# A change to a kernel

A Trainium2 kernel in raw Bass. Each change is traced through the code before it is run; then its result is given, and at the end why.

## The inputs

From the reference program:

~~~python
kernel_name = 'mk_conv_attn_hybrid_d4_conv_nhwc128_r4_fb3479'
~~~

The reference program's inputs, by name, type and shape:

~~~text
x: float32 [4, 16, 16, 32]
L0_conv_w_qkv: float32 [32, 96]
L0_conv_b_qkv: float32 [96]
L0_conv_w_dw: float32 [96, 1, 3, 3]
L0_conv_b_dw: float32 [96]
L0_conv_pconv_off_w: float32 [4, 8, 8, 3, 3]
L0_conv_w_off: float32 [4, 18, 32]
L0_conv_b_off: float32 [4, 18]
L0_conv_pconv_mask_w: float32 [8, 8, 3, 3]
L0_conv_w_mask: float32 [9, 32]
L0_conv_b_mask: float32 [9]
L0_conv_w_proj: float32 [32, 32]
L0_conv_b_proj: float32 [32]
L1_conv_reduction_kernel: float32 [32, 4]
L1_conv_attention_kernel: float32 [4, 4]
L1_conv_conv_kernels: float32 [4, 3, 3, 32, 32]
L1_conv_bias: float32 [4, 32]
L1_conv_bn_scale: float32 [32]
L1_conv_bn_bias: float32 [32]
L1_conv_bn_mean: float32 [32]
L1_conv_bn_var: float32 [32]
L2_attn_Wq: float32 [32, 32]
L2_attn_Wk: float32 [32, 32]
L2_attn_Wv: float32 [32, 32]
L2_ffn_router_w: float32 [32, 8]
L2_ffn_router_b: float32 [8]
L2_ffn_expert_w: float32 [8, 32, 32]
L2_ffn_expert_b: float32 [8, 32]
L3_attn_mask: bool [4, 1024]
L3_attn_wq_w: float32 [512, 32]
L3_attn_wq_b: float32 [512]
L3_attn_wk_w: float32 [512, 32]
L3_attn_wk_b: float32 [512]
L3_attn_wv_w: float32 [512, 32]
L3_attn_wv_b: float32 [512]
L3_attn_dense_w: float32 [32, 512]
L3_attn_dense_b: float32 [32]
L3_ffn_sigma: float32 [16]
L3_ffn_phi: float32 [1024, 16]
L3_ffn_M_u: float32 [4, 3, 32, 32]
L3_ffn_M_phi_plus: float32 [4, 16, 32, 32]
L3_ffn_M_phi_minus: float32 [4, 16, 32, 32]
L3_ffn_log_weights: float32 [4]
L3_ffn_gumbel: float32 [4]
~~~

## The kernel

This version passes the check below. Parts that the changes do not touch are left out, as marked.

~~~python
from contextlib import ExitStack
import concourse.bass as bass
from concourse import mybir
F32 = mybir.dt.float32
BF16 = mybir.dt.bfloat16
ALU = mybir.AluOpType
ACT = mybir.ActivationFunctionType
AX = mybir.AxisListType
P = 128
B, H, W, C = 4, 16, 16, 32
N = H * W
NH = N // P
T = B * NH
# ... lines 14 to 20 left out
NHEAD, D = 16, 32
HG = NHEAD * D // P
NF = 16
KU = 3
NSC = 4
STU = 2 * NF * D + KU * D
# ... lines 27 to 29 left out
BANK = 512
CST = (("ident", P), ("bmask", B), ("base", NH * 2 * J), ("boff", NOFF), ("pidx", 2), ("cs", 2 * NH),
# ... lines 32 to 34 left out
FRONT = (("wqkv", 3 * P), ("wdw", 27), ("bqkv", 3), ("bdw", 3), ("select", P), ("bmask8", B))
# ... lines 36 to 41 left out
XT = P + 1
LAGS = P + XT
PARITY = 2 * 3 * (P // 2)
TURN = (("cs_out", N), ("expand", NHEAD * D))
NPART = 3 * NHEAD
def width(block):
    return sum(n for _, n in block)
def columns(tensor, block):
    out, at = {}, 0
# ... lines 51 to 54 left out
class Steps:
    def __init__(self, semaphore, names):
        self.sem, self.names, self.said = semaphore, names.split(), 0
        assert len(set(self.names)) == len(self.names)
    def __getitem__(self, name):
        return self.names.index(name) + 1
    def step(self, name):
        assert self.names[self.said] == name, (self.names[self.said], name)
        self.said += 1
        return 1
def hybrid(nc, x_ch, cst_d, front_d, pw_d, l1_d, attk_d, l2_d, moe_d, moeb_d, l3w_d, l3b_d, l3_d, turn_d, sigma_d, stu_d, toep_d, parity_d, out, DBG=()):
    with ExitStack() as ctx:
        def sb(name, shape, dt=F32):
            return ctx.enter_context(nc.sbuf_tensor(name, shape, dt))
        def sem(name):
            return ctx.enter_context(nc.semaphore(name))
# ... lines 71 to 90 left out
        c, f, p1, p2, p3 = columns(cst, CST), columns(front, FRONT), columns(l1, L1), columns(l2, L2), columns(l3, L3)
        ident = c["ident"]
        identb = sb("identb", [P, P], BF16)
# ... lines 94 to 97 left out
        var_eps = sb("var_eps", [P, T])
        rstd = sb("rstd", [P, T])
# ... lines 100 to 115 left out
        arena = sb("arena", [P, 15296])
# ... lines 117 to 138 left out
        lsum = sb("lsum", [P, T])
        lneg = sb("lneg", [P, T])
        lvar = sb("lvar", [P, T])
        ln = sb("ln", [P, T * C])
# ... lines 143 to 168 left out
        ar_v, toep = arena[:, 8192:8192 + KU * N], arena[:, 8960:8960 + NF * LAGS + XT]
        att_ch, y1, x2, ctx_n, qc, kc, vt, ln_ch, x4d, x5p = (
# ... lines 171 to 182 left out
        turns = columns(late[:, 3072:3072 + width(TURN)], TURN)
# ... lines 184 to 187 left out
        den_ch, oc = late[0:32, 6912:6912 + T * P], late[0:2 * D, 7936:7936 + T * P]
# ... lines 189 to 192 left out
        parity = late3[:, 2608:2608 + PARITY]
        x3t, x4t, x5t, x6t = (late3[:, 1024 + i * N:1024 + (i + 1) * N] for i in range(4))
        lcen, lsq = comp[:, 0:T * C], comp[:, T * C:2 * T * C]
# ... lines 196 to 198 left out
        parts, stack1, stack2 = indexb[:, 0:1024], indexb[:, 1024:2048], indexb[:, 2048:3072]
        wmix_bd, rgt = late2[:, 2816:2816 + K2 * P], late2[:, 3968:3968 + T * E * E]
        ps = ctx.enter_context(nc.psum_tensor("ps", [P, 8, BANK], F32))
        d_x, d_cst, d_front, d_pw, d_l1, d_l2, d_moe, d_l3, d_stu, d_toep, d_parity, d_late, d_out = (
            sem("loaded_" + n) for n in ("x", "cst", "front", "pw", "l1", "l2", "moe", "l3", "stu", "toep", "parity", "late", "out"))
        v0 = Steps(sem("vector_front"), "identb neg1 pos1 base stats moments eps xg comp0 comp1 "
                   + " ".join(f"q{t}" for t in range(K2)) + " s20 s21 s30 s31 "
                   + " ".join(f"k{t} v{t}" for t in range(K2))
                   + " pos gate clamp near0 near1 near index rest0 rest1 rest2 rest3 low0 low1 low2 low3"
                   + " away hat0a hat0 gate1 sigmoid maskx hatm w4")
        a0 = Steps(sem("scalar_front"), "q k v s00 s01 s10 s11 qtok high0 high1 high2 high3 mid0 mid1 mid2 mid3"
                   " sigexp hat1a hat1")
        t0 = Steps(sem("tensor_front"), "comp q k v select offsets qtok table0 table1 table2 table3")
# ... lines 212 to 218 stand in the diff
        s_gp = sem("samples_in_psum")
        s_ge = sem("samples_copied")
        s_un = sem("unit_gathered")
        s_pk = sem("keys_product")
        s_pv = sem("values_product")
        s_px = sem("attention_exp")
        def unit_steps(u):
# ... lines 226 to 235 left out
        v1 = Steps(sem("vector_units"), " ".join(n for u in range(T + 3) for n in unit_steps(u)) + " inv att")
        t2 = Steps(sem("tensor_conv"), "attT proj poolred katt conv x2T")
        a2 = Steps(sem("scalar_conv"), "attT poolred kexp y1")
        v2 = Steps(sem("vector_conv"), "x1 stats moments eps xpad pool poolbd kmax kneg kinv katt mix0 mix1 mix2 mix3"
                   " mixbd0 mixbd1 mixbd2 bmix bsum binv bcent bshift x2 x2t")
        LN = "sum cen sq var eps ln "
        STACK = "ph pr pl s1b s2b "
        v3 = Steps(sem("vector_attn"), LN + "kc score0 " + " ".join(f"score{b + 1} first{b} second{b} neg{b}" for b in range(B - 1))
                   + f" first{B - 1} second{B - 1} neg{B - 1} sinv pt1 pt3 ctx x3")
        a3 = Steps(sem("scalar_attn"), "lnT qc vt " + " ".join(f"exp{b} exp{B + b}" for b in range(B)) + " pt0 pt2")
        t3 = Steps(sem("tensor_attn"), "lnT qc kc vt score0 score1 score2 score3 pt0 pt1 pt2 pt3 pv")
        v4 = Steps(sem("vector_moe"), LN + STACK + "rlog rgt req reqlt rsum rank rmax rsub chosen esel esum einv gated y ynorm x4")
        a4 = Steps(sem("scalar_moe"), "pm pd s1a s2a experts rexp")
        t4 = Steps(sem("tensor_moe"), "st0 st1 experts")
        v5 = Steps(sem("vector_linear"), LN + "cs0 cs1 " + STACK
# ... lines 251 to 270 stand in the diff
        q_mid = q_flat[:, W + 1:W + 1 + N]
        q_st = q_stack.rearrange("p (s y x) -> p s y x", s=2, y=H)
        xp = x1_pad[:].rearrange("p (y x) -> p y x", y=HP)
        kvv = kv[:].rearrange("p (j n) -> p j n", j=2)
        tabv = table[:].rearrange("p (q r s k d) -> p q r s k d", q=2, r=3, s=B * G, k=4)
        ohv = onehot[:].rearrange("p (u q j n) -> p u q j n", u=2, q=2, j=J)
        ixb = indexb[:].rearrange("p (u j n) -> p u j n", u=2, j=J)
        gv = gath.rearrange("p (r s d) -> p r s d", r=2, s=NH * J)
        tok = lambda ap: ap.rearrange("p (t c) -> p t c", t=T)
        tokhb = lambda ap: ap.rearrange("p (h b c) -> p h b c", b=B, h=NH)
        vcv = vcs.rearrange("p (t g n) -> p t g n", t=T, g=HG)
        fqv = fq.rearrange("p (g h b n) -> p g h b n", g=HG, h=NH, b=B)
        mcv = mcs.rearrange("p (g b s e) -> p g b s e", g=HG, b=B, s=2)
# ... lines 284 to 289 stand in the diff
        arv = ar_v.rearrange("p (i t e) -> p i t e", i=KU, t=T)
        AR_BANK = 4
        SELECTED = ((2, 0, NF * D), (3, NF * D, NF * D), (AR_BANK, 2 * NF * D, KU * D))
        WB = (0, 1, 6, 7)
        BROWS = slice(2 * C, 2 * C + 3)
        GRP = NH * J // 8
        def rep(ap, n):
            return ap.unsqueeze(len(ap.shape)).broadcast_to(list(ap.shape) + [n])
# ... lines 298 to 313 left out
        def shifted_queries(copy, r, s):
            tap = AROUND[4 * s + r]
            dy, dx = tap // 3 - 1, tap % 3 - 1
            rows, at = slice(r * C, (r + 1) * C), (dy + 1) * W + dx + 1
            cols = slice(max(0, -dx), W - max(0, dx))
# ... lines 319 to 332 left out
        def _(sp):
# ... lines 334 to 348 left out
            sp.dma_start(parity, parity_d).then_inc(d_parity, 16)
            sp.wait_ge(t5.sem, t5["kv3"])
            sp.dma_start(toep, toep_d).then_inc(d_toep, 16)
            sp.wait_ge(v6.sem, v6["x6"])
# ... lines 353 to 355 left out
        def _(pool_e):
            nc.gpsimd.memset(qkv_pad[:], 0.0).then_inc(g0.sem, g0.step("qkvpad"))
            nc.gpsimd.memset(q_flat[:], 0.0).then_inc(g0.sem, g0.step("qpad"))
            nc.gpsimd.memset(q_stack, 0.0).then_inc(g0.sem, g0.step("stackpad"))
            nc.gpsimd.memset(kv[:], 0.0).then_inc(g0.sem, g0.step("kvpad"))
            nc.gpsimd.memset(x1_pad[:], 0.0).then_inc(g0.sem, g0.step("xpad"))
            def power(out_ap, in_ap, exponent, name):
                nc.gpsimd.tensor_tensor(out=out_ap, in0=in_ap, in1=exponent, op=ALU.pow).then_inc(g0.sem, g0.step(name))
            pool_e.wait_ge(d_cst, 16)
            pool_e.wait_ge(v0.sem, v0["eps"])
            power(rstd[:, 0:1], var_eps[:, 0:1], c["neghalf"][:, 0:1], "rstd0")
            pool_e.wait_ge(d_l1, 32)
            nc.gpsimd.tensor_scalar(bn_var_eps[:], p1["bnvar"], 1e-5, None, ALU.add).then_inc(g0.sem, g0.step("bnvar"))
            pool_e.wait_ge(g0.sem, g0["bnvar"])
            power(bn_inv[:], bn_var_eps[:], c["neghalf"][:, 0:1], "bninv")
            pool_e.wait_ge(d_stu, 32)
            power(sig4[:], stu_sig[:], c["quarter"], "sigma")
            pool_e.wait_ge(v0.sem, v0["w4"])
            pool_e.wait_ge(a0.sem, a0["hat1"])
            for u in range(max(POOL_K, POOL_V + 1)):
                if u < POOL_K:
                    pool_e.wait_ge(s_ge, groups(u))
                    if u:
                        pool_e.wait_ge(v1.sem, v1[f"dots{u - 1}"])
                    keys_product(nc.gpsimd, u).then_inc(s_pk, 1)
                if 1 <= u <= POOL_V:
                    pool_e.wait_ge(v1.sem, v1[f"w4p{u - 1}"])
                    values_product(nc.gpsimd, u - 1).then_inc(s_pv, 1)
            def minus(out_ap, in_ap, part, name, after):
                steps, before = after
                pool_e.wait_ge(steps.sem, steps[before])
                nc.gpsimd.tensor_tensor(out=out_ap, in0=in_ap, in1=part, op=ALU.subtract).then_inc(gw.sem, gw.step(name))
            LROWS = slice(3 * C, P)
            pool_e.wait_ge(v2.sem, v2["eps"])
            power(rstd[:, 0:1], var_eps[:, 0:1], c["neghalf"][:, 0:1], "rstd1")
            pool_e.wait_ge(aw.sem, aw["mhi"])
            minus(moe[:], moe[:], moe_w1[:], "mres", (g0, "rstd1"))
            pool_e.wait_ge(aw.sem, aw["mbh"])
            minus(moeb[BROWS, :], moeb[BROWS, :], bias_hi("m"), "mbres", (gw, "mres"))
            pool_e.wait_ge(aw.sem, aw["lhi"])
            minus(l3w[:], l3w[:], w1, "lres", (gw, "mbres"))
            pool_e.wait_ge(aw.sem, aw["lbh"])
            minus(l3b[BROWS, :], l3b[BROWS, :], bias_hi("l"), "lbres", (gw, "lres"))
            pool_e.wait_ge(aw.sem, aw["mmid"])
            minus(moe_w1[LROWS, :], moe[LROWS, :], moe_w2[LROWS, :], "mlow", (gw, "lbres"))
            pool_e.wait_ge(aw.sem, aw["mbm"])
            minus(moe_w2[BROWS, :], moeb[BROWS, :], bias_mid("m"), "mblow", (gw, "mlow"))
            pool_e.wait_ge(aw.sem, aw["lmid"])
# ... lines 404 to 412 stand in the diff
                    mk = msel[:, 0:2 * NF * D].rearrange("p (m k e) -> p m k e", m=2, k=NF)
                    nc.gpsimd.tensor_tensor(out=mk, in0=mk, in1=rep(sig4[:].unsqueeze(1).broadcast_to([P, 2, NF]), D),
                                            op=ALU.mult).then_inc(g0.sem, g0.step("sm"))
                    pool_e.wait_ge(t3.sem, t3["pv"])
                    pool_e.wait_ge(g0.sem, g0["sm"])
                    nc.gpsimd.memset(stack2[BROWS, :], 1.0).then_inc(g0.sem, g0.step("ones"))
                if v is v4:
                    pool_e.wait_ge(a4.sem, a4["experts"])
                    pool_e.wait_ge(v4.sem, v4["esel"])
                    nc.gpsimd.tensor_tensor(out=tce(gated[:, NV * E * C:]),
                                            in0=experts.rearrange("p (t e c) -> p t c e", e=E, c=C),
                                            in1=chosen[:].rearrange("p (t e) -> p t e", e=E)[:, NV:].unsqueeze(2)
                                            .broadcast_to([P, T - NV, C, E]), op=ALU.mult).then_inc(g0.sem, g0.step("gated"))
                    pool_e.wait_ge(aw.sem, aw["shi"])
                    minus(msel[:], msel[:], stu_w1, "sres", (g0, "gated"))
# ... lines 428 to 433 stand in the diff
            def copy(out_ap, in_ap, steps, name, scale=1.0):
                nc.scalar.activation(out_ap, in_ap, ACT.Copy, scale=scale).then_inc(steps.sem, steps.step(name))
            act.wait_ge(g0.sem, g0["qkvpad"])
            act.wait_ge(d_front, 16)
            for j, (name, src) in enumerate((("q", ps[:, 0, 0:N]), ("k", ps[:, 0, N:2 * N]), ("v", ps[:, 1, 0:N]))):
                if j == 0:
                    act.wait_ge(t0.sem, t0["v"])
                nc.scalar.activation(qkvp[:, j, 1:1 + H, 1:1 + W], img(src), ACT.Identity, bias=f["bqkv"][:, j:j + 1])\
                    .then_inc(a0.sem, a0.step(name))
            act.wait_ge(g0.sem, g0["stackpad"])
# ... lines 444 to 475 left out
            def unit_exp(u):
                act.wait_ge(v1.sem, v1[f"peak{u}"])
                at = (u % NH * B + u // NH) * G
# ... lines 479 to 486 left out
            nc.scalar.activation(hat1, away, ACT.Abs, bias=neg1[:]).then_inc(a0.sem, a0.step("hat1a"))
            act.wait_ge(a0.sem, a0["hat1a"])
            nc.scalar.activation(hats.rearrange("p (n z) -> p n z", z=2)[:, :, 1], hat1, ACT.Relu,
                                 bias=pos1[:], scale=-1.0).then_inc(a0.sem, a0.step("hat1"))
# ... lines 491 to 513 left out
            for r, bank in enumerate(WB):
                at = lambda ap: ap.rearrange("p (g r e) -> p g r e", g=HG, r=4)[:, :, r, :]
# ... lines 516 to 545 left out
            for n, w in (("m", moe_w2[:]), ("l", w2)):
                act.wait_ge(gw.sem, gw[n + "blow"])
                two = slice(2 * C, 2 * C + 2)
# ... lines 549 to 559 left out
            pr = prob.rearrange("p (b k) -> p b k", b=B)
            for b, h in ((b, h) for b in range(B) for h in range(NH)):
                t = h * B + b
                if h == 0:
                    act.wait_ge(v3.sem, v3[f"neg{b}"])
# ... lines 565 to 570 left out
            def stacked(v, a, t, bias=True):
                act.wait_ge(v.sem, v["pr"])
                copy(partv[:, :, 1, :], tok(lsq), a, "pm")
                copy(partv[:, :, 3, :], partv[:, :, 0, :], a, "pd")
                act.wait_ge(t.sem, t["st0"])
                copy(stack1[:, 0:BANK], psb[0][:, 0:BANK], a, "s1a")
                if bias:
                    copy(stack2[0:2 * C, 0:BANK], psb[0][0:2 * C, 0:BANK], a, "s2a")
            stacked(v4, a4, t4)
            act.wait_ge(v4.sem, v4["rlog"])
            copy(experts.rearrange("p (t n) -> p t n", t=T - NV), ps[:, NV:, 0:E * C], a4, "experts")
            act.wait_ge(v4.sem, v4["rsub"])
            nc.scalar.activation(rexp[:], rexp[:], ACT.Exp).then_inc(a4.sem, a4.step("rexp"))
            act.wait_ge(g0.sem, g0["sm"])
# ... lines 585 to 587 left out
            for t in range(T):
                h = t // B
                act.wait_ge(t5.sem, t5[f"k{t}"])
                nc.scalar.activation(fk[:, t * BANK:(t + 1) * BANK], ps[:, 2 * t % 8, :], ACT.Exp, bias=neg1[:])\
                    .then_inc(a5.sem, a5.step(f"ek{t}"))
                act.wait_ge(t5.sem, t5[f"v{t}"])
                copy(vcv[:, t, :, 0:P], ps[:, (2 * t + 1) % 8, :].rearrange("p (g n) -> p g n", g=HG), a5, f"vc{t}",
                     c["cs"][:, 2 * h:2 * h + 1])
            def act_copy(out_ap, in_ap):
                return nc.scalar.activation(out_ap, in_ap, ACT.Copy)
            for i in range(8):
                act.wait_ge(t5.sem, t5[f"q{i}"])
                nc.scalar.activation(fq[:, i * BANK:(i + 1) * BANK], ps[:, i % 4, :], ACT.Exp, bias=neg1[:])\
                    .then_inc(a5.sem, a5.step(f"eq{i}"))
                if i in (1, 5):
                    act.wait_ge(t5.sem, t5[f"kv{i // 2}"])
                    keys_sums(act_copy, i // 2)
                    heads_products(act_copy, i // 2).then_inc(a5.sem, a5.step(f"kv{i // 2}"))
            act.wait_ge(gw.sem, gw["sres"])
            copy(stu_w2, msel[:], aw, "smid")
            for half in range(2):
                act.wait_ge(t5.sem, t5[f"den{half}"])
                copy(den_ch[:, half * BANK:(half + 1) * BANK], ps[0:32, half, :], a5, f"dc{half}")
# ... lines 611 to 624 stand in the diff
            def layernorm(src, v, pool_step):
                X = tok(src)
                nv.reduce_sum(lsum[:], X, axis=AX.X).then_inc(v.sem, v.step("sum"))
                dve.wait_ge(v.sem, v["sum"])
                nv.scalar_tensor_tensor(out=tok(lcen), in0=rep(lsum[:], C), scalar=-1.0 / C, in1=X,
                                        op0=ALU.mult, op1=ALU.add).then_inc(v.sem, v.step("cen"))
                dve.wait_ge(v.sem, v["cen"])
                nv.tensor_tensor(out=lsq, in0=lcen, in1=lcen, op=ALU.mult).then_inc(v.sem, v.step("sq"))
                dve.wait_ge(v.sem, v["sq"])
                nv.reduce_sum(lvar[:], tok(lsq), axis=AX.X).then_inc(v.sem, v.step("var"))
                dve.wait_ge(v.sem, v["var"])
                nv.tensor_scalar(var_eps[:], lvar[:], 1.0 / C, 1e-5, ALU.mult, ALU.add).then_inc(v.sem, v.step("eps"))
                dve.wait_ge(g0.sem, g0[pool_step])
                nv.tensor_tensor(out=tok(ln[:]), in0=tok(lcen), in1=rep(rstd[:], C), op=ALU.mult)\
                    .then_inc(v.sem, v.step("ln"))
            def stacked(v, a, t, bias=True):
                dve.wait_ge(v.sem, v["ln"])
                nv.tensor_copy(partv[:, :, 0, :], tok(ln[:])).then_inc(v.sem, v.step("ph"))
                dve.wait_ge(v.sem, v["ph"])
                nv.tensor_tensor(out=tok(lsq), in0=tok(ln[:]), in1=partv[:, :, 0, :], op=ALU.subtract)\
                    .then_inc(v.sem, v.step("pr"))
                dve.wait_ge(a.sem, a["pm"])
                nv.tensor_tensor(out=partv[:, :, 2, :], in0=tok(lsq), in1=partv[:, :, 1, :], op=ALU.subtract)\
                    .then_inc(v.sem, v.step("pl"))
                dve.wait_ge(t.sem, t["st1"])
                nv.tensor_copy(stack1[:, BANK:], psb[1][:, 0:BANK]).then_inc(v.sem, v.step("s1b"))
                if bias:
                    nv.tensor_copy(stack2[0:2 * C, BANK:], psb[1][0:2 * C, 0:BANK]).then_inc(v.sem, v.step("s2b"))
            def moments_of(src, v):
# ... lines 654 to 657 left out
                nv.tensor_scalar(var_eps[:, 0:1], moments[:, 1:2], 1e-5, None, ALU.add).then_inc(v.sem, v.step("eps"))
            dve.wait_ge(d_cst, 16)
            nv.tensor_copy(identb[:], ident).then_inc(v0.sem, v0.step("identb"))
# ... lines 661 to 668 left out
            dve.wait_ge(g0.sem, g0["rstd0"])
# ... lines 670 to 891 left out
            for i in range(3):
                taps = slice(3 * i, 3 * i + 3)
# ... lines 894 to 939 left out
            dve.wait_ge(t3.sem, t3["pv"])
# ... lines 941 to 964 left out
            nv.reduce_max(rmax[:], te(rlog[:]), axis=AX.X).then_inc(v4.sem, v4.step("rmax"))
            dve.wait_ge(v4.sem, v4["rmax"])
            nv.tensor_tensor(out=te(rexp[:]), in0=te(rlog[:]), in1=rep(rmax[:], E), op=ALU.subtract)\
                .then_inc(v4.sem, v4.step("rsub"))
            nv.tensor_scalar(chosen[:], rank[:], 2.0, None, ALU.is_lt).then_inc(v4.sem, v4.step("chosen"))
            dve.wait_ge(v4.sem, v4["chosen"])
            dve.wait_ge(a4.sem, a4["rexp"])
            nv.tensor_tensor(out=chosen[:], in0=chosen[:], in1=rexp[:], op=ALU.mult).then_inc(v4.sem, v4.step("esel"))
            dve.wait_ge(v4.sem, v4["esel"])
            nv.reduce_sum(rsum[:], te(chosen[:]), axis=AX.X).then_inc(v4.sem, v4.step("esum"))
            dve.wait_ge(v4.sem, v4["esum"])
            nv.reciprocal(rsum[:], rsum[:]).then_inc(v4.sem, v4.step("einv"))
            dve.wait_ge(v4.sem, v4["einv"])
            nv.tensor_tensor(out=tce(gated[:, 0:NV * E * C]),
                             in0=ps[:, 0:NV, 0:E * C].rearrange("p t (e c) -> p t c e", e=E),
                             in1=te(chosen[:])[:, 0:NV].unsqueeze(2).broadcast_to([P, NV, C, E]), op=ALU.mult)\
                .then_inc(v4.sem, v4.step("gated"))
            dve.wait_ge(g0.sem, g0["gated"])
            dve.wait_ge(v4.sem, v4["gated"])
            nv.reduce_sum(lsq, gated.rearrange("p (n e) -> p n e", e=E), axis=AX.X).then_inc(v4.sem, v4.step("y"))
            dve.wait_ge(v4.sem, v4["y"])
            nv.tensor_tensor(out=tok(lsq), in0=tok(lsq), in1=rep(rsum[:], C), op=ALU.mult)\
                .then_inc(v4.sem, v4.step("ynorm"))
            dve.wait_ge(v4.sem, v4["ynorm"])
            nv.tensor_tensor(out=x4t, in0=x3t, in1=lsq, op=ALU.add).then_inc(v4.sem, v4.step("x4"))
            dve.wait_ge(v4.sem, v4["x4"])
# ... lines 991 to 996 left out
            for t in range(T):
# ... lines 998 to 1003 left out
                nv.tensor_scalar(vcv[:, t, :, P:2 * P], ps[:, (2 * t + 1) % 8, :].rearrange("p (g n) -> p g n", g=HG),
                                 c["cs"][:, 2 * h + 1:2 * h + 2], None, ALU.mult).then_inc(v5.sem, v5.step(f"vs{t}"))
            for i in range(8):
                blk = slice(i * BANK, (i + 1) * BANK)
# ... lines 1008 to 1010 left out
                if i in (3, 7):
                    dve.wait_ge(t5.sem, t5[f"kv{i // 2}"])
                    keys_sums(nv.tensor_copy, i // 2).then_inc(v5.sem, v5.step(f"ks{i // 2}"))
                if i == 3:
                    heads_products(nv.tensor_copy, 1).then_inc(v5.sem, v5.step("kv1"))
            dve.wait_ge(v5.sem, v5["ks3"])
            dve.wait_ge(a5.sem, a5["kv2"])
            nv.tensor_tensor(out=ks_bd.rearrange("p (g n h) -> p g n h", g=HG, h=NHEAD),
                             in0=rep(ks_sb[:].rearrange("p (g n) -> p g n", g=HG), NHEAD),
# ... lines 1020 to 1026 stand in the diff
                dn = dv.rearrange("p (b h) n -> p b h n", h=NH)
                dp = den_p[:, half * 4 * NPART:(half + 1) * 4 * NPART].rearrange("p (t r n) -> p t r n", t=4, r=3)
                dt = ps[:, DB[half], 0:4 * 2 * NHEAD].rearrange("p (b h s n) -> p b h s n", b=2, h=NH, s=2)
                dve.wait_ge(t5.sem, t5[f"denT{half}"])
                for h in range(NH):
                    nv.tensor_scalar(dn[:, :, h, :], dt[:, :, h, 0, :], c["cs"][:, 2 * h:2 * h + 1], 1e-5, ALU.mult, ALU.add)\
                        .then_inc(v5.sem, v5.step(f"cos{half}{h}"))
                for h in range(NH):
                    dve.wait_ge(v5.sem, v5[f"cos{half}{h}"])
                    nv.scalar_tensor_tensor(out=dn[:, :, h, :], in0=dt[:, :, h, 1, :], scalar=c["cs"][:, 2 * h + 1:2 * h + 2],
                                            in1=dn[:, :, h, :], op0=ALU.mult, op1=ALU.add)\
# ... lines 1038 to 1041 left out
                for part, name, less in ((0, f"dh{half}", f"dr{half}"), (1, f"dm{half}", f"ds{half}")):
                    nv.tensor_copy(dp[:, :, part, :], dv).then_inc(v5.sem, v5.step(name))
                    dve.wait_ge(v5.sem, v5[name])
                    nv.tensor_tensor(out=dv, in0=dv, in1=dp[:, :, part, :], op=ALU.subtract).then_inc(v5.sem, v5.step(less))
                    dve.wait_ge(v5.sem, v5[less])
                nv.tensor_copy(dp[:, :, 2, :], dv).then_inc(v5.sem, v5.step(f"dl{half}"))
            for i in range(8):
                half, hg = i // HG, i % HG
                q = fqv[:, hg, :, 2 * half:2 * half + 2, :].rearrange("p h b n -> p b h n")
# ... lines 1051 to 1076 stand in the diff
                nv.scalar_tensor_tensor(out=x6t[:, cols], in0=ps[:, 4, cols], scalar=window[:, parity_of:parity_of + 1],
                                        in1=x5p[:, cols], op0=ALU.mult, op1=ALU.add)\
                    .then_inc(v6.sem, v6.step(("x6a", "x6")[parity_of]))
        @block.tensor
        def _(pe):
            def mm(out_ap, lhsT, rhs, start=True, stop=True):
                return nc.tensor.matmul(out_ap, lhsT, rhs, start=start, stop=stop)
            pe.wait_ge(d_pw, 16)
            for i in range(3):
                ins = mm(ps[:, 6, i * NOFF:(i + 1) * NOFF], pw[:, i * P:(i + 1) * P], pw[:, 3 * P:])
# ... lines 1087 to 1089 left out
            for j, (name, dst) in enumerate((("q", ps[:, 0, 0:N]), ("k", ps[:, 0, N:2 * N]), ("v", ps[:, 1, 0:N]))):
                mm(dst, f["wqkv"][:, j * P:(j + 1) * P], xg[:]).then_inc(t0.sem, t0.step(name))
            pe.wait_ge(v0.sem, v0["q8"])
            mm(ps[:, 7, 0:N + 2 * (W + 1)], f["select"], q_flat[:]).then_inc(t0.sem, t0.step("select"))
            pe.wait_ge(a0.sem, a0["s11"])
            pe.wait_ge(v0.sem, v0["s31"])
            for h in range(NH):
                hs = slice(h * P, (h + 1) * P)
# ... lines 1098 to 1105 left out
            for i in range(4):
                if i == 2:
                    pe.wait_ge(v0.sem, v0["gate"])
                for k in range(4):
                    at = (i // 2) * P + (k // 2) * W + k % 2
# ... lines 1111 to 1189 left out
            pe.wait_ge(v3.sem, v3["ln"])
# ... lines 1191 to 1208 left out
            def turned(b):
                pe.wait_ge(a3.sem, a3[f"exp{B + b}"])
                for r in range(3):
                    ins = nc.tensor.transpose(ps[:, b, r * P:(r + 1) * P], prob[:, (b * 3 + r) * P:(b * 3 + r + 1) * P],
                                              ident)
                ins.then_inc(t3.sem, t3.step(f"pt{b}"))
# ... lines 1215 to 1227 left out
            ins.then_inc(t3.sem, t3.step("pv"))
            def stacked(v, a, t, bias=True, tiles=range(T)):
                pe.wait_ge(v.sem, v["pl"])
                pe.wait_ge(a.sem, a["pd"])
                for i, tile in enumerate(tiles):
                    ins = nc.tensor.transpose(psb[i // 4][:, i % 4 * P:(i % 4 + 1) * P],
                                              parts[:, tile * P:(tile + 1) * P], identb[:])
                    if i % 4 == 3:
                        ins.then_inc(t.sem, t.step(f"st{i // 4}"))
                pe.wait_ge(a.sem, a["s2a" if bias else "s1a"])
                pe.wait_ge(v.sem, v["s2b" if bias else "s1b"])
# ... lines 1239 to 1244 left out
            pe.wait_ge(g0.sem, g0["ones"])
# ... lines 1246 to 1262 left out
            for hg in range(HG):
# ... lines 1264 to 1283 left out
                ins.then_inc(t5.sem, t5.step(f"kv{hg}"))
            pe.wait_ge(v5.sem, v5["ksb"])
            def to_tokens(half):
# ... lines 1287 to 1289 left out
                for i in range(4):
                    at = (4 * half + i) * P
                    ins = nc.tensor.transpose(ps[:, DB[half], i * 32:(i + 1) * 32], den_ch[:, at:at + P], ident[0:32, 0:32])
                ins.then_inc(t5.sem, t5.step(f"denT{half}"))
            def to_rows(half):
# ... lines 1295 to 1300 left out
                ins.then_inc(t5.sem, t5.step(f"dp{half}"))
            for b in range(B):
# ... lines 1303 to 1307 left out
                if b % 2:
                    ins.then_inc(t5.sem, t5.step(f"den{b // 2}"))
# ... lines 1310 to 1312 left out
            def expand(i):
# ... lines 1314 to 1316 left out
                if i >= len(EB):
                    pe.wait_ge(v5.sem, v5[f"qn{i - len(EB)}"])
                mm(ps[:, EB[i % len(EB)], :], expandb[0:NPART, hg * P:(hg + 1) * P],
                   den_parts[0:NPART, half * BANK:(half + 1) * BANK]).then_inc(t5.sem, t5.step(f"ex{i}"))
            def output(i):
                half, hg = i // HG, i % HG
                pe.wait_ge(v5.sem, v5[f"qn{i}"])
                if i == 0:
                    pe.wait_ge(v5.sem, v5["kv3"])
                for b in (2 * half, 2 * half + 1):
                    n = hg * B + b
                    ins = mm(ps[0:2 * D, 1 + half, b % 2 * N:(b % 2 + 1) * N], mcs[:, n * 2 * D:(n + 1) * 2 * D],
                             fqv[:, hg, :, b, :], start=hg == 0 and b % 2 == 0, stop=hg == HG - 1 and b % 2 == 1)
                if hg == HG - 1:
                    ins.then_inc(t5.sem, t5.step(f"out{half}"))
            for i in range(HG):
                expand(i)
            to_rows(1)
            output(0)
            for i in range(HG, 2 * HG):
# ... lines 1337 to 1373 stand in the diff
            pe.wait_ge(d_toep, 16)
            pe.wait_ge(a6.sem, a6["vp5"])
            pe.wait_ge(v6.sem, v6["vm5"])
# ... lines 1377 to 1383 stand in the diff
                add(EVEN, toep[:, at + P:at + LAGS - 1], v_diff[:, k * N + P:(k + 1) * N])
                add(BOTH, toep[:, at:at + P], v_sum[:, k * N:(k + 1) * N])
            at, taps = NF * LAGS, [ar_v[:, i * N:(i + 1) * N] for i in range(KU)]
            shift = toep[:, at:at + P]
            add(BOTH, ident, taps[0])
            add(ODD, ident, taps[1][:, EVEN])
            add(EVEN, shift, taps[1][:, ODD])
            ins = add(BOTH, shift, taps[2], stop=True)
            ins.then_inc(t6.sem, t6.step("out"))
def kernel(**inputs):
# ... lines 1394 to 1488 left out
    parity = np.zeros((P, 2, 3, P // 2), f32)
    for r in range(2):
        parity[:, r, 1] = p[:, None] == 2 * np.arange(P // 2)[None, :] + r
    parity = parity.reshape(P, -1)
# ... lines 1493 to 1506 left out
~~~

## The check

Each version is built for the chip and then run in the instruction-level simulator with its race detector on. The run must end, and the outputs must be finite and agree with the reference within bounds. A version can fail by a data race, a semaphore race, a deadlock, NaN or inf, wrong values, a read of memory that it has not written, or a refusal by the build. The simulator fills memory that was never written with NaN and refuses most reads of bytes that still belong to an earlier tile.

## Change 1, to the kernel above

~~~diff
--- before.py
+++ after.py
@@ -212,7 +212,7 @@
         g0 = Steps(sem("pool_steps"), "qkvpad qpad stackpad kvpad xpad rstd0 bnvar bninv sigma "
                    + ""
                    + " rstd1 rstd2 sm ones rstd3 gated rstd4 "
-                   "rstd5")
+                   "rstd50 rstd51")
         s_bc = sem("index_spread")
         s_bce = sem("index_copied")
         s_oh = sem("onehot_ready")
@@ -251,20 +251,21 @@
                    + " ".join(f"fk{t} vs{t}" for t in range(T)) + " fq0 fq1 fq2 fq3 ks1 kv1 fq4 fq5 fq6 fq7 ks3 ksb kv3 bias"
                    + " "
                    + " ".join(f"cos{i}0 cos{i}1 den{i}0 den{i}1 inv{i} dh{i} dr{i} dm{i} ds{i} dl{i}" for i in range(2)) + " "
-                   + " ".join(f"qn{i}" for i in range(8)) + " oc0 oc1 x5")
+                   + " ".join(f"qn{i}" for i in range(8)) + " oc0 x50 oc1 x51")
         a5 = Steps(sem("scalar_linear"), "pm pd s1a s2a expand " + " ".join(f"ek{t} vc{t}" for t in range(T))
                    + " eq0 eq1 kv0 eq2 eq3 eq4 eq5 kv2 eq6 eq7 dc0 dc1 dp0 dp1")
         t5 = Steps(sem("tensor_linear"), "st0 st1 " + " ".join(f"k{t} v{t}" for t in range(T))
                    + " q0 q1 kv0 q2 q3 kv1 q4 q5 kv2 q6 q7 kv3 den0 denT0 den1 denT1 dp0 "
-                   + "ex0 ex1 ex2 ex3 dp1 ex4 ex5 ex6 out0 ex7 out1 fold")
+                   + "ex0 ex1 ex2 ex3 dp1 ex4 ex5 ex6 out0 ex7 fold0 out1 fold1")
         tw = Steps(sem("tensor_weights"), "wd sel")
         aw = Steps(sem("scalar_weights"), "mhi sel0 sel1 sel2 mbh wdw0 wdb0 wdw1 wdb1 wdw2 wdb2 wdw3 wdb3 lhi lb1 lbh mmid mbm lmid lbm mw2m mw2h lw2m lw2h shi smid")
         gw = Steps(sem("pool_weights"), "mres mbres lres lbres mlow mblow llow lblow sres slow")
         vz = Steps(sem("vector_select"), "z zmax zneg zinv soft zgt zeq zeqlt zadd rank hard diff w lenp length win wrow wcol wpick nwpick")
         az = Steps(sem("scalar_select"), "exp")
-        v6 = Steps(sem("vector_stu"), LN + "ph pr pl s1b " + " ".join(f"vm{t}" for t in range(T)) + " ar1 x6a x6")
-        a6 = Steps(sem("scalar_stu"), "x5p pm pd s1a " + " ".join(f"vp{t}" for t in range(T)) + " ar0")
-        t6 = Steps(sem("tensor_stu"), "x5p st0 st1 " + " ".join(f"v{t}" for t in range(T)) + " out")
+        v6 = Steps(sem("vector_stu"), "sum0 cen0 sq0 var0 eps0 ln0 ph0 pr0 sum1 cen1 pl0 sq1 var1 eps1 ln1 ph1 pr1 pl1 s1b "
+                   + " ".join(f"vm{t}" for t in range(T)) + " ar1 x5p1 x6a x6")
+        a6 = Steps(sem("scalar_stu"), "pm0 pd0 s1a pm1 pd1 vp0 vp1 vp2 vp3 ar0 x5p0 vp4 vp5 vp6 vp7")
+        t6 = Steps(sem("tensor_stu"), "st0 v0 v1 st1 " + " ".join(f"v{t}" for t in range(2, T)) + " out")
         block = ctx.enter_context(nc.Block())
         img = lambda ap: ap.rearrange("p (y x) -> p y x", y=H)
         qkvp = qkv_pad[:].rearrange("p (j y x) -> p j y x", j=3, y=HP)
@@ -284,6 +285,13 @@
         partv = parts.rearrange("p (t r c) -> p t r c", t=T, r=4)
         NV = T - 3
         tce = lambda ap: ap.rearrange("p (t c e) -> p t c e", e=E, c=C)
+        def half_of(ap, q):
+            return ap.rearrange("p (q n) -> p q n", q=2)[:, q, :]
+        def small(q):
+            return ps[:, 6 + q, 0:KU * BANK // 4], ps[:, 6 + q, KU * BANK // 4:]
+        TILES = [(r * B + b, r, b) for q in range(2) for r in range(2) for b in (2 * q, 2 * q + 1)]
+        arp = ar_v.rearrange("p (i r q n) -> p i r q n", i=KU, r=2, q=2)
+        x5pv = x5p.rearrange("p (r q n) -> p r q n", r=2, q=2)
         DB = (2, 7)
         EB = (3, 4, 5, 6, 7, 0)
         psb = [ps[:, i, :].bitcast(BF16) for i in range(2)]
@@ -404,9 +412,9 @@
             minus(w1[LROWS, :], l3w[LROWS, :], w2[LROWS, :], "llow", (gw, "mblow"))
             pool_e.wait_ge(aw.sem, aw["lbm"])
             minus(w2[BROWS, :], l3b[BROWS, :], bias_mid("l"), "lblow", (gw, "llow"))
-            for i, v in enumerate((v3, v4, v5, v6)):
+            for i, v in enumerate((v3, v4, v5)):
                 pool_e.wait_ge(v.sem, v["eps"])
-                pool_e.wait_ge(*((gw.sem, gw["lblow"]), (g0.sem, g0["ones"]), (gw.sem, gw["sres"]), (gw.sem, gw["slow"]))[i])
+                pool_e.wait_ge(*((gw.sem, gw["lblow"]), (g0.sem, g0["ones"]), (gw.sem, gw["sres"]))[i])
                 power(rstd[:], var_eps[:], c["neghalf"], f"rstd{i + 2}")
                 if v is v3:
                     pool_e.wait_ge(aw.sem, aw["sel2"])
@@ -428,6 +436,11 @@
                 if v is v5:
                     pool_e.wait_ge(aw.sem, aw["smid"])
                     minus(stu_w1[LROWS, :], msel[LROWS, :], stu_w2[LROWS, :], "slow", (g0, "rstd4"))
+            for half in range(2):
+                cols = slice(half * T // 2, (half + 1) * T // 2)
+                pool_e.wait_ge(v6.sem, v6[f"eps{half}"])
+                pool_e.wait_ge(*((gw.sem, gw["slow"]), (g0.sem, g0["rstd50"]))[half])
+                power(rstd[:, cols], var_eps[:, cols], c["neghalf"][:, cols], f"rstd5{half}")
         @block.scalar
         def _(act):
             act.dma_start(cst[:], cst_d).then_inc(d_cst, 16)
@@ -611,14 +624,23 @@
             for half in range(2):
                 act.wait_ge(t5.sem, t5[f"dp{half}"])
                 copy(den_parts[0:NPART, half * BANK:(half + 1) * BANK], psb[0][0:NPART, 0:BANK], a5, f"dp{half}")
-            act.wait_ge(t6.sem, t6["x5p"])
-            copy(x5p, ps[:, 5, 0:N], a6, "x5p")
-            stacked(v6, a6, t6, bias=False)
-            for t in range(T):
-                act.wait_ge(t6.sem, t6[f"v{t}"])
+            def middle(q):
+                pv = half_of(parts, q).rearrange("p (t r c) -> p t r c", r=4, c=C)
+                act.wait_ge(v6.sem, v6[f"pr{q}"])
+                copy(pv[:, :, 1, :], half_of(lsq, q).rearrange("p (t c) -> p t c", c=C), a6, f"pm{q}")
+                copy(pv[:, :, 3, :], pv[:, :, 0, :], a6, f"pd{q}")
+            middle(0)
+            act.wait_ge(t6.sem, t6["st0"])
+            copy(stack1[:, 0:BANK], ps[:, 6, :].bitcast(BF16)[:, 0:BANK], a6, "s1a")
+            middle(1)
+            for i, (t, _, _) in enumerate(TILES):
+                act.wait_ge(t6.sem, t6[f"v{i}"])
                 copy(v_sum.rearrange("p (k t e) -> p k t e", k=NF, t=T)[:, :, t, :],
-                     ps[:, 2 * (t % 3), :].rearrange("p (k e) -> p k e", k=NF), a6, f"vp{t}")
-            copy(arv[:, :, 0:B, :], ps[:, 6, 0:B * KU * D].rearrange("p (b i e) -> p i b e", b=B, i=KU), a6, "ar0")
+                     ps[:, 2 * (i % 3), :].rearrange("p (k e) -> p k e", k=NF), a6, f"vp{i}")
+                if i == 3:
+                    taps, by_parity = small(0)
+                    copy(arp[:, :, :, 0, :], taps.rearrange("p (i r n) -> p i r n", i=KU, r=2), a6, "ar0")
+                    copy(x5pv[:, :, 0, :], by_parity.rearrange("p (r n) -> p r n", r=2), a6, "x5p0")
         @block.vector
         def _(dve):
             nv = nc.vector
@@ -1020,7 +1042,8 @@
                              in1=c["headsel"].rearrange("p (g h) -> p g h", g=HG).unsqueeze(2)
                              .broadcast_to([P, HG, 2 * B, NHEAD]), op=ALU.mult).then_inc(v5.sem, v5.step("ksb"))
             heads_products(nv.tensor_copy, 3).then_inc(v5.sem, v5.step("kv3"))
-            nv.tensor_tensor(out=tok(x4d), in0=tok(x4t), in1=p3["denseb"].unsqueeze(1).broadcast_to([P, T, D]),
+            nv.tensor_tensor(out=x4d.rearrange("p (b h c) -> p h b c", b=B, h=NH), in0=tokhb(x4t),
+                             in1=p3["denseb"].unsqueeze(1).unsqueeze(1).broadcast_to([P, NH, B, D]),
                              op=ALU.add).then_inc(v5.sem, v5.step("bias"))
             for half in range(2):
                 dv = den[:, half * 4 * NHEAD:(half + 1) * 4 * NHEAD].rearrange("p (t n) -> p t n", t=4)
@@ -1051,26 +1074,70 @@
                 dve.wait_ge(t5.sem, t5[f"ex{i}"])
                 nv.tensor_tensor(out=q, in0=q, in1=ps[:, EB[i % len(EB)], :].rearrange("p (b h n) -> p b h n", b=2, h=NH),
                                  op=ALU.mult).then_inc(v5.sem, v5.step(f"qn{i}"))
-            halves = [slice(i * BANK, (i + 1) * BANK) for i in range(2)]
+            def turned(q):
+                dve.wait_ge(t5.sem, t5[f"out{q}"])
+                nv.tensor_tensor(out=oc[:, q * BANK:(q + 1) * BANK].rearrange("p (b n) -> p b n", b=2),
+                                 in0=ps[0:2 * D, 1 + q, :].rearrange("p (b n) -> p b n", b=2),
+                                 in1=turns["cs_out"][0:2 * D, :].unsqueeze(1).broadcast_to([2 * D, 2, N]), op=ALU.mult)\
+                    .then_inc(v5.sem, v5.step(f"oc{q}"))
+            def centred(q):
+                xq, cen = half_of(x5t, q), half_of(lcen, q)
+                dve.wait_ge(t5.sem, t5[f"fold{q}"])
+                nv.tensor_tensor(out=xq, in0=half_of(x4d, q), in1=ps[:, (0, 3)[q], 0:P], op=ALU.add)\
+                    .then_inc(v5.sem, v5.step(f"x5{q}"))
+                dve.wait_ge(v5.sem, v5[f"x5{q}"])
+                nv.reduce_sum(half_of(lsum[:], q), tiles4(xq), axis=AX.X).then_inc(v6.sem, v6.step(f"sum{q}"))
+                dve.wait_ge(v6.sem, v6[f"sum{q}"])
+                nv.scalar_tensor_tensor(out=tiles4(cen), in0=rep(half_of(lsum[:], q), C), scalar=-1.0 / C, in1=tiles4(xq),
+                                        op0=ALU.mult, op1=ALU.add).then_inc(v6.sem, v6.step(f"cen{q}"))
+            def variance(q):
+                cen, sq = half_of(lcen, q), half_of(lsq, q)
+                dve.wait_ge(v6.sem, v6[f"cen{q}"])
+                nv.tensor_tensor(out=sq, in0=cen, in1=cen, op=ALU.mult).then_inc(v6.sem, v6.step(f"sq{q}"))
+                dve.wait_ge(v6.sem, v6[f"sq{q}"])
+                nv.reduce_sum(half_of(lvar[:], q), tiles4(sq), axis=AX.X).then_inc(v6.sem, v6.step(f"var{q}"))
+                dve.wait_ge(v6.sem, v6[f"var{q}"])
+                nv.tensor_scalar(half_of(var_eps[:], q), half_of(lvar[:], q), 1.0 / C, 1e-5, ALU.mult, ALU.add)\
+                    .then_inc(v6.sem, v6.step(f"eps{q}"))
+            def parts_of(q):
+                return half_of(parts, q).rearrange("p (t r c) -> p t r c", r=4, c=C)
+            def normalised(q):
+                lnq = tiles4(half_of(ln[:], q))
+                dve.wait_ge(g0.sem, g0[f"rstd5{q}"])
+                nv.tensor_tensor(out=lnq, in0=tiles4(half_of(lcen, q)), in1=rep(half_of(rstd[:], q), C), op=ALU.mult)\
+                    .then_inc(v6.sem, v6.step(f"ln{q}"))
+                dve.wait_ge(v6.sem, v6[f"ln{q}"])
+                nv.tensor_copy(parts_of(q)[:, :, 0, :], lnq).then_inc(v6.sem, v6.step(f"ph{q}"))
+                dve.wait_ge(v6.sem, v6[f"ph{q}"])
+                nv.tensor_tensor(out=tiles4(half_of(lsq, q)), in0=lnq, in1=parts_of(q)[:, :, 0, :], op=ALU.subtract)\
+                    .then_inc(v6.sem, v6.step(f"pr{q}"))
+            def low(q):
+                dve.wait_ge(a6.sem, a6[f"pm{q}"])
+                nv.tensor_tensor(out=parts_of(q)[:, :, 2, :], in0=tiles4(half_of(lsq, q)), in1=parts_of(q)[:, :, 1, :],
+                                 op=ALU.subtract).then_inc(v6.sem, v6.step(f"pl{q}"))
+            tiles4 = lambda ap: ap.rearrange("p (t c) -> p t c", c=C)
             dve.wait_ge(d_late, 32)
-            for i, hs in enumerate(halves):
-                dve.wait_ge(t5.sem, t5[f"out{i}"])
-                nv.tensor_tensor(out=oc[:, hs].rearrange("p (b n) -> p b n", b=2),
-                                 in0=ps[0:2 * D, 1 + i, :].rearrange("p (b n) -> p b n", b=2),
-                                 in1=turns["cs_out"][0:2 * D, :].unsqueeze(1).broadcast_to([2 * D, 2, N]), op=ALU.mult)\
-                    .then_inc(v5.sem, v5.step(f"oc{i}"))
-            dve.wait_ge(t5.sem, t5["fold"])
-            nv.tensor_tensor(out=x5t, in0=x4d, in1=ps[:, 0, 0:N], op=ALU.add).then_inc(v5.sem, v5.step("x5"))
-            dve.wait_ge(v5.sem, v5["x5"])
-            layernorm(x5t, v6, "rstd5")
-            stacked(v6, a6, t6, bias=False)
-            for t in range(T):
-                dve.wait_ge(t6.sem, t6[f"v{t}"])
+            turned(0)
+            centred(0)
+            variance(0)
+            turned(1)
+            normalised(0)
+            centred(1)
+            low(0)
+            variance(1)
+            normalised(1)
+            low(1)
+            dve.wait_ge(t6.sem, t6["st1"])
+            nv.tensor_copy(stack1[:, BANK:], ps[:, 7, :].bitcast(BF16)[:, 0:BANK]).then_inc(v6.sem, v6.step("s1b"))
+            for i, (t, _, _) in enumerate(TILES):
+                dve.wait_ge(t6.sem, t6[f"v{i}"])
                 nv.tensor_copy(v_diff.rearrange("p (k t e) -> p k t e", k=NF, t=T)[:, :, t, :],
-                               ps[:, 2 * (t % 3) + 1, :].rearrange("p (k e) -> p k e", k=NF))\
-                    .then_inc(v6.sem, v6.step(f"vm{t}"))
-            nv.tensor_copy(arv[:, :, B:, :], ps[:, 7, 0:B * KU * D].rearrange("p (b i e) -> p i b e", b=B, i=KU))\
-                .then_inc(v6.sem, v6.step("ar1"))
+                               ps[:, 2 * (i % 3) + 1, :].rearrange("p (k e) -> p k e", k=NF))\
+                    .then_inc(v6.sem, v6.step(f"vm{i}"))
+            taps, by_parity = small(1)
+            nv.tensor_copy(arp[:, :, :, 1, :], taps.rearrange("p (i r n) -> p i r n", i=KU, r=2)).then_inc(v6.sem, v6.step("ar1"))
+            nv.tensor_copy(x5pv[:, :, 1, :], by_parity.rearrange("p (r n) -> p r n", r=2)).then_inc(v6.sem, v6.step("x5p1"))
+            dve.wait_ge(v6.sem, v6["x5p1"])
             dve.wait_ge(t6.sem, t6["out"])
             for parity_of in range(2):
                 cols = slice(parity_of * B * D, (parity_of + 1) * B * D)
@@ -1337,37 +1404,53 @@
                 expand(i)
                 if i < 2 * HG - 1:
                     output(i - HG + 1)
+            def fold(q):
+                pe.wait_ge(v5.sem, v5[f"oc{q}"])
+                for i in range(4):
+                    at = (4 * q + i) * P
+                    ins = mm(ps[:, (0, 3)[q], i * D:(i + 1) * D], oc[:, at:at + P], c["fold"][0:2 * D, :])
+                ins.then_inc(t5.sem, t5.step(f"fold{q}"))
+            def by_parity(q):
+                xq = half_of(x5t, q).rearrange("p (b h c) -> p b h c", b=2, h=NH)
+                pe.wait_ge(v5.sem, v5[f"x5{q}"])
+                for r in range(2):
+                    for h in range(NH):
+                        at = r * (PARITY // 2) + (1 - h) * (P // 2)
+                        mm(small(q)[1][:, r * P // 2:(r + 1) * P // 2], parity[:, at:at + P], xq[:, :, h, :],
+                           start=h == 0, stop=h == 1)
+            def stack_half(q):
+                pe.wait_ge(v6.sem, v6[f"pl{q}"])
+                pe.wait_ge(a6.sem, a6[f"pd{q}"])
+                for i in range(4):
+                    t = 4 * q + i
+                    ins = nc.tensor.transpose(ps[:, 6 + q, :].bitcast(BF16)[:, i * P:(i + 1) * P],
+                                              parts[:, t * P:(t + 1) * P], identb[:])
+                ins.then_inc(t6.sem, t6.step(f"st{q}"))
             for i in range(HG, 2 * HG):
                 output(i)
-            for b in range(B):
-                if b % 2 == 0:
-                    pe.wait_ge(v5.sem, v5[f"oc{b // 2}"])
-                for h in range(NH):
-                    ins = mm(ps[:, 0, (h * B + b) * D:(h * B + b + 1) * D], oc[:, (b * NH + h) * P:(b * NH + h + 1) * P],
-                             c["fold"][0:2 * D, :])
-            ins.then_inc(t5.sem, t5.step("fold"))
-            pe.wait_ge(v5.sem, v5["x5"])
+                if i == 2 * HG - 2:
+                    fold(0)
             pe.wait_ge(d_parity, 16)
-            for r in range(2):
-                for h in range(NH):
-                    at = r * (PARITY // 2) + (1 - h) * (P // 2)
-                    ins = mm(ps[:, 5, r * P:(r + 1) * P], parity[:, at:at + P], x5t[:, h * P:(h + 1) * P],
-                             start=r == 0 and h == 0, stop=r == 1 and h == 1)
-            ins.then_inc(t6.sem, t6.step("x5p"))
-            stacked(v6, a6, t6, bias=False, tiles=[h * B + b for b in range(B) for h in range(NH)])
+            by_parity(0)
+            fold(1)
+            by_parity(1)
+            stack_half(0)
+            pe.wait_ge(a6.sem, a6["s1a"])
             pe.wait_ge(gw.sem, gw["slow"])
-            tokens = stack1.rearrange("p (b i r) -> p b r i", b=B, r=2)
-            for t in range(T):
-                r, b, two = t // B, t % B, 2 * C
-                if t == 2:
-                    pe.wait_ge(a6.sem, a6["x5p"])
-                if t >= 3:
-                    pe.wait_ge(a6.sem, a6[f"vp{t - 3}"])
-                    pe.wait_ge(v6.sem, v6[f"vm{t - 3}"])
-                for out_ap, w in ((ps[:, 6 + t // B, t % B * KU * D:(t % B + 1) * KU * D], slice(2 * NF * D, STU)),
-                                  (ps[:, 2 * (t % 3), :], slice(0, NF * D)), (ps[:, 2 * (t % 3) + 1, :], slice(NF * D, 2 * NF * D))):
+            tokens, two = stack1.rearrange("p (b i r) -> p b r i", b=B, r=2), 2 * C
+            for i, (_, r, b) in enumerate(TILES):
+                if i == 2:
+                    stack_half(1)
+                if i >= 3:
+                    pe.wait_ge(a6.sem, a6[f"vp{i - 3}"])
+                    pe.wait_ge(v6.sem, v6[f"vm{i - 3}"])
+                if i == 4:
+                    pe.wait_ge(v6.sem, v6["s1b"])
+                taps = small(b // 2)[0].rearrange("p (i t e) -> p i t e", i=KU, t=4)[:, :, i % 4, :]
+                for out_ap, w in ((taps, slice(2 * NF * D, STU)),
+                                  (ps[:, 2 * (i % 3), :], slice(0, NF * D)), (ps[:, 2 * (i % 3) + 1, :], slice(NF * D, 2 * NF * D))):
                     ins = two_passes(out_ap, (tokens[:, b, r, :], stu_w1[:, w]), (tokens[0:two, b, r, :], stu_w2[0:two, w]))
-                ins.then_inc(t6.sem, t6.step(f"v{t}"))
+                ins.then_inc(t6.sem, t6.step(f"v{i}"))
             EVEN, ODD, BOTH = slice(0, P), slice(P, 2 * P), slice(0, 2 * P)
             def add(to, lags, values, **kw):
                 return mm(ps[:, 4, to], lags, values, **{"start": False, "stop": False, **kw})
@@ -1377,7 +1460,7 @@
             for k in range(NF):
                 at = k * LAGS
                 add(ODD, toep[:, at + P + 1:at + LAGS], v_diff[:, k * N:k * N + P], start=k == 0)
-            pe.wait_ge(a6.sem, a6["ar0"])
+            pe.wait_ge(a6.sem, a6["vp7"])
             pe.wait_ge(v6.sem, v6["ar1"])
             for k in range(NF):
                 at = k * LAGS
~~~

### Trace

1. Hunks in order.
   - `g0`: `rstd5` becomes `rstd50 rstd51`.
   - `v5`, `t5`, `v6`, `a6`, `t6` get new step lists.
   - New helpers: `half_of`, `small(q)` (bank 6+q, columns 0:384 and 384:512), `TILES`, `arp`, `x5pv`.
   - Pool: the loop drops v6, and two half powers are added.
   - ACT: `middle`, `s1a` from bank 6, `vp0..7` in TILES order, `ar0` and `x5p0` after i == 3.
   - DVE: `x4d` is stored (b h c). The tail runs in halves, `s1b` reads bank 7, and `ar1`, `x5p1` come last.
   - PE: `fold(q)` to banks 0/3, `by_parity(q)` and `stack_half(q)` to banks 6/7, then v tiles in TILES order. The `ar0` wait becomes `vp7`.

2. Does every `step` assertion hold?
   - DVE emits oc0 x50 sum0 cen0 sq0 var0 eps0 oc1 ln0 ph0 pr0 x51 sum1 cen1 pl0 sq1 var1 eps1 ln1 ph1 pr1 pl1 s1b vm0..7 ar1 x5p1 x6a x6. Split by semaphore, that gives v5 `oc0 x50 oc1 x51` and exactly the v6 list.
   - ACT emits pm0 pd0 s1a pm1 pd1 vp0..3 ar0 x5p0 vp4..7, which matches.
   - PE: i=6 gives ex6, then output(3) = out0. i=7 gives ex7. Then output(4), (5), (6), fold0, output(7) = out1, fold1, which matches t5.
   - t6 gets st0 v0 v1 st1 v2..v7 out, as listed.
   - Pool: rstd50, rstd51.

3. Is there a cycle of waits?
   - fold(0) needs oc0, which needs out0. DVE reaches `turned(0)` after qn7, which needs ex7, already issued.
   - `centred(0)` needs fold0, after output(6) only. PE then does output(7), and by_parity(0) waits x50.
   - fold(1) needs oc1, and DVE's `turned(1)` needs out1. Closed.
   - `normalised(0)` needs rstd50, so eps0 and `slow`. `slow` needs `smid`, which ACT issues before the den halves.
   - `low(0)` needs pm0, which needs pr0. `stack_half(0)` needs pl0 and pd0. s1a needs st0, and PE waits s1a before v0.
   - At i=2 `stack_half(1)` needs pl1 and pd1. ACT runs `middle(1)` before vp0, waiting only pr1, and DVE reaches pr1 without any v tile.
   - i=3 needs vp0 and vm0. vm0 follows s1b, which needs st1, issued at i=2.
   - i=4 needs s1b. No cycle.

4. Layout of x4d and x5t. `x4d.rearrange("p (b h c) -> p h b c")` takes `tokhb(x4t)` from (h b c). Both are [P,2,4,32], and denseb broadcasts to the same shape. fold(q) uses `at = (4q+i)*P`, and oc columns are b then h, so slot 4q+i is (b h). x5t half q therefore holds batches 2q and 2q+1. `by_parity` takes `xq[:, :, h, :]`, [P,2,32], into 64 columns. `parity[:, at:at+P]` keeps its former indices. Output (r, b%2, c) lands in `x5pv[:, :, q, :]`, column r*128 + q*64 + n, the order the final `x5p[:, cols]` reads.

5. Layout of the stack. The old code transposed tiles h*B+b in (b, h) order. parts is now already (b h), so `4q+i` gives the same stack1 columns. s1a covers columns 0:512, batches 0 and 1. TILES is t = 0,1,4,5 then 2,3,6,7, so i < 4 reads only batches 0 and 1. i=4 waits s1b. Closed.

6. Taps. `small(b//2)[0]` is 3*4*32 = 384 columns, and slot i%4 = 2r + b%2. The output is [P,3,32] against 96 weight columns, equal counts. Slot 3 ends at 2*128+128 = 384, inside the bank. `arp[:, :, :, q, :]` has n = 64, giving column t = 4r+2q+b%2, the old order. `v_sum` and `v_diff` use the true t.

7. First Toeplitz pass. `v_diff[:, k*N:k*N+P]` is t = 0..3, which are TILES i = 0,1,4,5. Is the unchanged wait on `vp5`, `vm5` enough? Yes: vm5 covers i=5, and bank 4, last used by tile 5 (2*(5%3)=4), has been read. The other half (t=4..7, i=2,3,6,7) and v_sum follow `vp7` and `ar1`. ar0 and x5p0 precede vp7 in ACT's count, so both are covered.

8. PSUM banks.
   - fold(0) writes bank 0, last held by ex5 (EB[5]). oc0 comes after qn7 in v5's count, so that read is over. Bank 2's open accumulation for half 1 is a different bank.
   - fold(1) writes bank 3, last held by ex6, read by qn6.
   - by_parity(0) writes bank 6 (ex3) after x50. by_parity(1) writes bank 7 (ex4) after x51.
   - v0 overwrites banks 0 and 1, v1 banks 2 and 3. Their readers (x50, oc0, oc1, x51) precede pl0, which PE has waited for.
   - Banks 4 and 5 at i=2 held ex7 and ex2, read by qn7 and qn2.

9. Same-bank concurrency in 6 and 7. ACT reads bank 6 for s1a after st0. PE's next bank 6 write is tap i=0, behind `a6["s1a"]`. ACT reads bank 6 again after v3, and PE tiles 4..7 use bank 7. DVE's s1b reads bank 7 after st1. v2 and v3 write bank 6 and low banks, and i=4 waits s1b. DVE reads bank 7 again after v7, with only bank 4 written afterwards. Do the readers themselves meet? vp reads even banks and vm odd ones. ar0 on bank 6 has no DVE partner. Closed.

10. Does a transpose or a later start spoil the parked parity result? Transposes fill 512 bf16, i.e. fp32 columns 0:256, and taps 0:384; parity sits at 384:512. The Trainium skill's PSUM page says that `first_mm` clears bits over the bank, not data. Each parity group (h=0 start, h=1 stop) is finished before the next start. The taps groups also finish one at a time.

11. SBUF orders. pr0 is ordered before pm0's read, and `low(0)` waits pm0. sq1 writes lsq half 1, and pm0 reads half 0: disjoint. var_eps and rstd slices 0:4 and 4:8 agree between Pool and DVE. DVE waits on its own semaphore between dependent ops (x5, sum, cen, sq, var, ln, ph), as the skill's Vector engine page demands. ar_v may share bytes with oc. oc's last reader is fold(1), before v0..v3 on PE, and the TensorE page gives matmuls in-order completion. ACT writes ar0 after v3.

12. Could vp0 write v_sum over live layernorm data? ACT issues it after pm1, hence after pr1, so lcen and ln are done with. Only `low(1)`'s read of lsq half 1 and of parts is not ordered against it. lsq lies in `comp` and parts in `indexb`; the definitions of `comp` and `v_sum` are left out. No printed line shows an overlap. vm0 follows s1b, so v_diff is clear.

13. Last reads. DVE waits `x5p1` and `t6["out"]`. The latter follows PE's wait on vp7, so x5p0 is ordered too.

14. Nothing traced leads to a failure. The riskiest access is the tap write into bank 6 where the transposed stack stands, closed by `pe.wait_ge(a6.sem, a6["s1a"])`, with s1b for bank 7. The residual risk is a hidden alias of v_sum with lsq, or a name clash in left-out lines. The forecast is that the version passes.

Verdict before the run: it passes the check (chance of passing: 83 in 100).

### Result

The version passed the check.

## Why change 1 passed

A near version failed with a data race:

~~~text
RaceCondition: Single-core race (core 0)
READ(arena) without proper synchronization with prior op WRITE(arena) which is Activation instruction #267, but this READ is only synchronized with Activation instructions through #266.
Prior Instruction I-665 : ACT Activation wait:S[tensor_stu]>=9 out=[dt.float32@arena_set+192:[[15296, 128], [256, 16], [1, 32]]] in=[dt.float32@ps_set:[[4096, 128], [1, 512]], 0, 1, 0] func=ActivationFunctionType.Copy  update:S[scalar_stu]++1
[cut]
~~~

From that version to this one:

~~~diff
--- before.py
+++ after.py
@@ -1461,5 +1461,5 @@
                 at = k * LAGS
                 add(ODD, toep[:, at + P + 1:at + LAGS], v_diff[:, k * N:k * N + P], start=k == 0)
-            pe.wait_ge(a6.sem, a6["ar0"])
+            pe.wait_ge(a6.sem, a6["vp7"])
             pe.wait_ge(v6.sem, v6["ar1"])
             for k in range(NF):
~~~

The easiest break is the second Toeplitz pass. `add(BOTH, toep[:, at:at + P], v_sum[:, k * N:(k + 1) * N])` reads all eight token tiles of `v_sum`. Before the change `ar0` was the last `a6` step, so waiting for it covered every `vp`. The change copies `ar0` at `if i == 3:`, and in the new list `ar0` is count 10, `vp5` 13, `vp6` 14 and `vp7` 15. The new `pe.wait_ge(a6.sem, a6["vp7"])` therefore covers `vp6`, `vp7` and also `ar0`. `ar1` follows `vm7` on the Vector engine and covers `v_diff`.

The near version waits for `ar0` there. That adds nothing after `vp5`. Its message fits: the write waits for `tensor_stu` >= 9, which is `v6`, and its offset 192 = 6 * 32 is t = 6, the tile of i = 6. So Activation #267 is `vp6`, and the read is ordered only through #266, `vp5`. The message does not name the reader; it is likely the `v_sum` matmul.

The rule comes from the message and the code: a semaphore wait covers, of the steps on that semaphore, only those up to its count, so a wait on the writer's semaphore must reach the last writer or a later step.

The trace in hindsight. The forecast was right. Step 7 decided it: it takes the first pass as t = 0..3, covered by `vp5` and `vm5`, and puts the rest and `v_sum` behind `vp7` and `ar1`, with `ar0` and `x5p0` earlier in the count. The near run confirms that need. Step 14 ranked the bank 6 tap write as riskiest instead; its closing line holds. One word is too narrow: step 12 says that only `low(1)`'s reads are not ordered against `vp0`, but the transposes of `stack_half(1)` also read `parts`, and PE issues them after `v1`, while `vp0` waits only for `v0`. Step 12 rested on left-out definitions of `comp` and `v_sum`; the pass settles, for the simulator, that no reported race arose between `vp0` and `low(1)`. The chip was not run.

To carry over. When a copy is moved earlier in an engine's step list, recheck each wait that named it: if it used to be the last step, the wait may have been covering later-numbered writers, and must now name the last one that the reader needs or a later step, unless another wait covers that writer.
